# A change to a kernel

A Trainium2 kernel in Tile for eight cores. Each change is traced through the code before it is run; then its result is given, and at the end why.

## The inputs

From the reference program:

~~~python
kernel_name = 'mk_conv_seq_d1_conv_nchw256_4e88a3'
~~~

The reference program's inputs, by name, type and shape, before any split over the cores:

~~~text
x: bfloat16 [32, 256, 80, 80]
L0_conv_w1: bfloat16 [128, 256]
L0_conv_bn1_g: bfloat16 [128]
L0_conv_bn1_b: bfloat16 [128]
L0_conv_bn1_m: bfloat16 [128]
L0_conv_bn1_v: bfloat16 [128]
L0_conv_router_w: bfloat16 [4, 128]
L0_conv_router_b: bfloat16 [4]
L0_conv_ew: bfloat16 [4, 128, 128, 3, 3]
L0_conv_ebn_g: bfloat16 [4, 128]
L0_conv_ebn_b: bfloat16 [4, 128]
L0_conv_ebn_m: bfloat16 [4, 128]
L0_conv_ebn_v: bfloat16 [4, 128]
L0_conv_w3: bfloat16 [256, 128]
L0_conv_bn3_g: bfloat16 [256]
L0_conv_bn3_b: bfloat16 [256]
L0_conv_bn3_m: bfloat16 [256]
L0_conv_bn3_v: bfloat16 [256]
~~~

## The kernel

This version passes the check below.

~~~python
from concourse import bass, mybir
from concourse.libnrt import PhysicalAddress, get_dma_mask_from_physical, logical_to_physical_core_id
from concourse.masks import make_identity
BF = mybir.dt.bfloat16
F32 = mybir.dt.float32
ALU = mybir.AluOpType
ACTF = mybir.ActivationFunctionType
AX = mybir.AxisListType
NB = 4
T = 800
H2 = 400
TT = 100
NT = T // TT
NX = 8
ND = 6
UNITS = 33
AL = 2
E = 4
EPS = 0.001
P0 = "L0_conv_"
def input_shard_spec():
    return {}
def _pa(logical):
    return PhysicalAddress.from_phys(logical_to_physical_core_id(logical, 0))
def kernel(tc, ins, outs):
    nc = tc.nc
    out = outs[0]
    POOL = mybir.EngineType.Pool
    pid = nc.partition_id()
    is0 = pid == 0
    not0 = pid != 0
    oo = out[:].rearrange("b (h c) y x -> b c h (y x)", h=2)
    xx = ins["x"][:].rearrange("b (h c) y x -> b c h (y x)", h=2)
    with (
        tc.sbuf_pool(name="const", bufs=1) as cp,
        tc.sbuf_pool(name="slots", bufs=1) as sp,
        tc.sbuf_pool(name="xin", bufs=3) as xp,
        tc.sbuf_pool(name="work", bufs=2) as wp,
        tc.sbuf_pool(name="yes", bufs=5) as yp,
        tc.sbuf_pool(name="fin", bufs=3) as fp,
        tc.sbuf_pool(name="route", bufs=2) as rp,
        tc.psum_pool(name="mm", bufs=4) as pp,
    ):
        x0 = [sp.tile([128, 2 * H2], BF, name=f"x0{i}") for i in range(2)]
        xring = [sp.tile([128, 2 * T], BF, name=f"xr{i}") for i in range(NX)]
        slots = [sp.tile([128, 8, 2 * T], BF, name=f"slot{i}") for i in range(NB)]
        ident = cp.tile([128, 128], BF, name="ident")
        xgs, xis, parts, wds, yes, prs, fins = {}, {}, {}, {}, {}, {}, {}
        def place(u, r):
            return (0, r * T + u * H2, H2) if u < 2 else (u - 1, r * T, T)
        def ntok(u):
            return H2 if u < 2 else T
        def xtile(u):
            return x0[u][:] if u < 2 else xring[u % NX][:]
        def hv(ap, n):
            return ap[:, :2 * n].rearrange("p (h t) -> p h t", h=2)
        def jv(ap, n):
            return ap[:, :n].rearrange("p (j t) -> p j t", t=H2)
        def conv(u):
            n = ntok(u)
            nj = n // H2
            xt = hv(xtile(u), n)
            ps = pp.tile([128, 2, 512], F32, name="ps", tag="mm")
            for k in range(2):
                for j in range(nj):
                    nc.tensor.matmul(ps[:, j, :H2], lhsT=w1T[:, k, :], rhs=xt[:, k, j * H2:(j + 1) * H2], start=(k == 0), stop=(k == 1))
            xis[u] = xi = fp.tile([128, T], BF, name="xi")
            nc.scalar.activation(out=jv(xi, n), in_=ps[:, :nj, :H2], func=ACTF.Silu, scale=sc[:, 0:1], bias=sh[:, 0:1])
        def route_l(u):
            xi = xis[u]
            nt = ntok(u) // TT
            pl = pp.tile([128, NT, E], F32, name="pl", tag="mm")
            for t in range(nt):
                nc.tensor.matmul(pl[:TT, t, :], lhsT=xi[:, t * TT:(t + 1) * TT], rhs=rwT[:], start=True, stop=True)
            def small(name, *shape):
                return rp.tile([128, NT, *shape], F32, name=name)[:TT, :nt]
            L = small("L", E)
            nc.vector.tensor_tensor(out=L, in0=pl[:TT, :nt], in1=rbt[:TT, :nt], op=ALU.add)
            lj = L.unsqueeze(2).to_broadcast([TT, nt, E, E])
            le = L.unsqueeze(3).to_broadcast([TT, nt, E, E])
            gt = small("gt", E, E)
            eq = small("eq", E, E)
            nc.vector.tensor_tensor(out=eq, in0=lj, in1=le, op=ALU.is_equal)
            nc.vector.tensor_tensor(out=gt, in0=lj, in1=le, op=ALU.is_gt)
            nc.vector.tensor_tensor(out=eq, in0=eq, in1=tri[:TT, :nt], op=ALU.mult)
            nc.vector.tensor_tensor(out=gt, in0=gt, in1=eq, op=ALU.add)
            rank = small("rank", E)
            nc.vector.tensor_reduce(out=rank, in_=gt, axis=AX.X, op=ALU.add)
            mask = small("mask", E)
            parts[u] = L, rank, mask, small("ml", E), rp.tile([128, NT], F32, name="s2")[:TT, :nt], small("d", E)
        def route_m(u):
            L, rank, mask, ml, s2, d = parts[u]
            nt = ntok(u) // TT
            nc.vector.tensor_scalar(out=mask, in0=rank, scalar1=1.5, scalar2=None, op0=ALU.is_lt)
            nc.vector.tensor_tensor(out=ml, in0=mask, in1=L, op=ALU.mult)
            nc.vector.tensor_reduce(out=s2, in_=ml, axis=AX.X, op=ALU.add)
            nc.vector.scalar_tensor_tensor(out=d, in0=s2.unsqueeze(2).to_broadcast([TT, nt, E]), scalar=-0.5, in1=L, op0=ALU.mult, op1=ALU.add)
        def route_t(u):
            L, rank, mask, ml, s2, d = parts[u]
            nt = ntok(u) // TT
            nc.scalar.activation(out=d, in_=d, func=ACTF.Tanh)
            wds[u] = wd = rp.tile([128, NT, E], BF, name="wd")
            nc.vector.scalar_tensor_tensor(out=wd[:TT, :nt], in0=d, scalar=1.0, in1=mask, op0=ALU.add, op1=ALU.mult)
        def route(u):
            route_l(u)
            route_m(u)
            route_t(u)
        def expert(u, e):
            xi, n = xis[u], ntok(u)
            nj = n // H2
            pe_ = pp.tile([128, 2, 512], F32, name="pe_", tag="mm")
            for j in range(nj):
                nc.tensor.matmul(pe_[:, j, :H2], lhsT=ewT[:, e, :], rhs=xi[:, j * H2:(j + 1) * H2], start=True, stop=True)
            yes[u, e] = ye = yp.tile([128, T], BF, name="ye")
            nc.scalar.activation(out=jv(ye, n), in_=pe_[:, :nj, :H2], func=ACTF.Silu, scale=sc[:, 1 + e:2 + e], bias=sh[:, 1 + e:2 + e])
        def weigh(u, e):
            if e == 0:
                prs[u] = wp.tile([128, E, T], BF, name="pr")
            wd, ye, pr, n = wds[u], yes[u, e], prs[u], ntok(u)
            pb = pp.tile([128, 2, 512], F32, name="pb", tag="mm")
            for t in range(n // TT):
                j, q = divmod(t, NT // 2)
                nc.tensor.matmul(pb[:, j, q * TT:(q + 1) * TT], lhsT=wd[:TT, t, e:e + 1].to_broadcast([TT, 128]), rhs=ident[:TT, :TT], start=True, stop=True)
            nc.vector.tensor_tensor(out=jv(pr[:, e, :], n), in0=pb[:, :n // H2, :H2], in1=jv(ye, n), op=ALU.mult)
        def last(u, *hs):
            if 0 in hs:
                fins[u] = fp.tile([128, 2 * T], BF, name="fin")
            n = ntok(u)
            nj = n // H2
            pr, fin, xt = prs[u], hv(fins[u], n), hv(xtile(u), n)
            po = {h: pp.tile([128, 2, 512], F32, name="po", tag="mm") for h in hs}
            for e in range(E):
                for h in hs:
                    for j in range(nj):
                        nc.tensor.matmul(po[h][:, j, :H2], lhsT=w3T[:, h, :], rhs=pr[:, e, j * H2:(j + 1) * H2], start=(e == 0), stop=(e == E - 1))
            for h in hs:
                so = wp.tile([128, T], BF, name="so")
                nc.scalar.activation(out=jv(so, n), in_=po[h][:, :nj, :H2], func=ACTF.Silu, scale=sc[:, 5 + h:6 + h], bias=sh[:, 5 + h:6 + h])
                nc.vector.tensor_tensor(out=fin[:, h, :], in0=so[:, :n], in1=xt[:, h, :], op=ALU.add)
        def xsrc(u, r):
            b, c, n = place(u, r)
            return xx[b][:, :, c:c + n]
        def groups(u):
            if u < 2:
                return [((1, 2, 3), early[2 * u]), ((4, 5, 6, 7), early[2 * u + 1])]
            return [((1, 2, 3, 4, 5, 6, 7), recv[u % NB])]
        def send(u):
            s = u % NB
            n = ntok(u)
            slot, fin = slots[s], fins[u]
            helped = range(ND, UNITS)
            lx, sx = u + 6, u + NX - NB
            if lx in helped:
                xgs[lx] = xp.tile([128, 2 * T], BF, name="xg")
            for gi, (cores, sem) in enumerate(groups(u)):
                for arm in tc.SwitchCoreId([POOL], n=128):
                    r = arm.logical % 8
                    base = arm.logical - r
                    me = int(arm)
                    if r == 0:
                        if gi == 0 and NB <= u + AL < UNITS:
                            z = (u + AL) % NB
                            done = u + AL - NB
                            free = 0xFFFF
                            peers = []
                            for q in (4, 5, 6, 7, 1, 2, 3):
                                to = _pa(base + q)
                                bit = 1 << ((get_dma_mask_from_physical(me, to.phys) & free).bit_length() - 1)
                                free &= ~bit
                                peers.append((to, bit))
                            to, bit = peers[0]
                            cc.remote_sem_update(ack[z], pid=to.pnc, routing_id=to.rid, dma_engine_mask=bit, release=[slots[z][:]] + ([xtile(done)] if done >= 2 else []))
                            cc.remote_dma_fused([
                                bass.RemoteDMATransfer(dma_engine_mask=bit, srcs=[], dsts=[bass.Dst(None, rid=to.rid, pnc=to.pnc, write_sem=ack[z].sem)])
                                for to, bit in peers[1:]
                            ])
                        total = {q: bin(get_dma_mask_from_physical(_pa(base + q).phys, me)).count("1") for q in range(1, 8)}
                        if gi == 0 and sx in helped:
                            cc.wait_inc(xrecv[sx % NX], total[1 + sx % 7], acquire=[xtile(sx)])
                        cc.wait_inc(sem, sum(total[q] for q in cores), acquire=[slot[:, cores[0]:cores[-1] + 1, :2 * n]])
                    elif r in cores:
                        to = _pa(base)
                        mask = get_dma_mask_from_physical(me, to.phys)
                        if u >= NB:
                            cc.wait_inc(ack[s], 1, block_collective=True)
                        if sx in helped and r == 1 + sx % 7:
                            cc.remote_dma(xtile(sx), xgs[sx][:], remote_sem=xrecv[sx % NX], pid=to.pnc, routing_id=to.rid, dma_engine_mask=mask)
                        cc.remote_dma(slot[:, r, :2 * n], fin[:, :2 * n], remote_sem=sem, pid=to.pnc, routing_id=to.rid, dma_engine_mask=mask)
                        if lx in helped:
                            nc.gpsimd.dma_start(out=hv(xtile(lx), T), in_=xsrc(lx, r))
                            if r == 1 + lx % 7:
                                nc.gpsimd.dma_start(out=hv(xgs[lx], T), in_=xsrc(lx, 0))
                for r in ((0,) if gi == 0 else ()) + cores:
                    b, c, n = place(u, r)
                    src = hv(fin[:] if r == 0 else slot[:, r], n)
                    nc.sync.dma_start(out=oo[b][:, :, c:c + n], in_=src, cond=is0)
        with tc.collective(replica_groups=[list(range(8))], shared_outs=[s[:] for s in slots] + [x[:] for x in xring], sems=2 * NB + NX + 4) as cc:
            recv, ack, xrecv, early = cc.sems[:NB], cc.sems[NB:2 * NB], cc.sems[2 * NB:2 * NB + NX], cc.sems[2 * NB + NX:]
            def load(u):
                b, c, n = place(u, 0)
                nc.sync.dma_start(out=hv(xtile(u), n), in_=xx[b][:, :, bass.ds(pid * T + c, n)])
            w1r = cp.tile([128, 256], BF, name="w1r")
            vec1 = cp.tile([4, 128], BF, name="vec1")
            vece = cp.tile([16, 128], BF, name="vece")
            vec3 = cp.tile([8, 128], BF, name="vec3")
            rwr = cp.tile([4, 128], BF, name="rwr")
            rbb = cp.tile([128, E], BF, name="rbb")
            ewr = cp.tile([128, E, 1152], BF, name="ewr")
            w3r = cp.tile([128, 2, 128], BF, name="w3r")
            w1T = cp.tile([128, 2, 128], BF, name="w1T")
            rwT = cp.tile([128, E], BF, name="rwT")
            ewT = cp.tile([128, E, 128], BF, name="ewT")
            w3T = cp.tile([128, 2, 128], BF, name="w3T")
            vt = cp.tile([128, 28], F32, name="vt")
            sc = cp.tile([128, 7], F32, name="sc")
            sh = cp.tile([128, 7], F32, name="sh")
            var = cp.tile([128, 7], F32, name="var")
            half = cp.tile([128, 7], F32, name="half")
            rbt = cp.tile([128, NT, E], F32, name="rbt")
            tri = cp.tile([128, NT, E, E], F32, name="tri")
            warm = cp.tile([128, 1], F32, name="warm")
            def tr(dst, src, n, m, act=False):
                ps = pp.tile([128, 128], BF, name="tps", tag="mm")
                nc.tensor.transpose(ps[:m, :n], src, ident[:n, :n])
                if act:
                    nc.scalar.copy(dst, ps[:m, :n])
                else:
                    nc.vector.tensor_copy(dst, ps[:m, :n])
            def tr2(dst, src):
                ps = pp.tile([128, 2, 128], BF, name="tps2", tag="mm")
                for i in range(2):
                    nc.tensor.transpose(ps[:, i, :], src[i], ident[:])
                nc.scalar.copy(dst, ps[:])
            def tr_ew(e):
                tr2(ewT[:, e:e + 2, :], [ewr[:, e + i, :].rearrange("o (c k) -> o c k", k=9)[:, :, 4] for i in range(2)])
            def scales_a(o, n, base):
                s = slice(o, o + n)
                nc.vector.tensor_scalar(out=var[:, s], in0=vt[:, base + 3 * n:base + 4 * n], scalar1=EPS, scalar2=None, op0=ALU.add)
                nc.gpsimd.tensor_tensor(out=var[:, s], in0=var[:, s], in1=half[:, s], op=ALU.pow)
            def scales_b(o, n, base):
                s = slice(o, o + n)
                nc.vector.tensor_tensor(out=sc[:, s], in0=var[:, s], in1=vt[:, base:base + n], op=ALU.mult)
                nc.vector.tensor_tensor(out=sh[:, s], in0=sc[:, s], in1=vt[:, base + 2 * n:base + 3 * n], op=ALU.mult)
                nc.vector.tensor_tensor(out=sh[:, s], in0=vt[:, base + n:base + 2 * n], in1=sh[:, s], op=ALU.subtract)
            def spin(k):
                ps = pp.tile([128, 128], F32, name="spin", tag="mm")
                for _ in range(k):
                    nc.tensor.matmul(ps[:], lhsT=ident[:], rhs=ident[:], start=True, stop=True)
            ew = ins[P0 + "ew"][:]
            def load_ew(e):
                nc.sync.dma_start(out=ewr[:, e], in_=ew[e].rearrange("o c a b -> o (c a b)"))
            with tc.manual_schedule():
                nc.scalar.dma_start(out=w1r[:], in_=ins[P0 + "w1"][:])
                load(0)
                for i, n in ((3, "bn1_v"), (0, "bn1_g"), (2, "bn1_m")):
                    nc.scalar.dma_start(out=vec1[i:i + 1, :], in_=ins[P0 + n][:].unsqueeze(0))
                make_identity(nc, ident[:])
                nc.gpsimd.dma_start(out=vec1[1:2, :], in_=ins[P0 + "bn1_b"][:].unsqueeze(0))
                nc.gpsimd.dma_start(out=rwr[:], in_=ins[P0 + "router_w"][:])
                for i, n in ((3, "ebn_v"), (0, "ebn_g"), (2, "ebn_m"), (1, "ebn_b")):
                    nc.gpsimd.dma_start(out=vece[4 * i:4 * i + 4, :], in_=ins[P0 + n][:])
                nc.vector.memset(warm[:], 0.0)
                nc.scalar.activation(out=warm[:], in_=warm[:], func=ACTF.Silu)
                nc.sync.dma_start(out=rbb[:], in_=ins[P0 + "router_b"][:].unsqueeze(0).to_broadcast([128, E]))
                load_ew(0)
                load_ew(1)
                load(1)
                load_ew(2)
                load_ew(3)
                for i, n in enumerate(("bn3_g", "bn3_b", "bn3_m", "bn3_v")):
                    nc.sync.dma_start(out=vec3[2 * i:2 * i + 2, :], in_=ins[P0 + n][:].rearrange("(h c) -> h c", h=2))
                nc.sync.dma_start(out=w3r[:], in_=ins[P0 + "w3"][:].rearrange("(h o) c -> o h c", h=2))
                for u in range(2, ND):
                    load(u)
                nc.vector.memset(half[:], -0.5)
                nc.vector.memset(tri[:], 0.0)
                for e in range(1, E):
                    nc.vector.memset(tri[:, :, e, 0:e], 1.0)
                spin(6)
                for k in range(2):
                    tr(w1T[:, k, :], w1r[:, k * 128:(k + 1) * 128], 128, 128)
                spin(8)
                tr(vt[:, 0:4], vec1[:], 4, 128)
                scales_a(0, 1, 0)
                scales_b(0, 1, 0)
                conv(0)
                tr(rwT[:], rwr[:], 4, 128)
                nc.vector.tensor_copy(rbt[:], rbb[:].unsqueeze(1).to_broadcast([128, NT, E]))
                spin(8)
                tr(vt[:, 4:20], vece[:], 16, 128)
                scales_a(1, 4, 4)
                route_l(0)
                tr_ew(0)
                conv(1)
                scales_b(1, 4, 4)
                expert(0, 0)
                route_m(0)
                route_t(0)
                expert(0, 1)
                tr_ew(2)
                tr(vt[:, 20:28], vec3[:], 8, 128)
                scales_a(5, 2, 20)
                route_l(1)
                weigh(0, 0)
                expert(0, 2)
                weigh(0, 1)
                expert(0, 3)
                weigh(0, 2)
                weigh(0, 3)
                scales_b(5, 2, 20)
                nc.vector.tensor_scalar(out=sc[:, 5:7], in0=sc[:, 5:7], scalar1=0.5, scalar2=None, op0=ALU.mult)
                tr2(w3T[:], [w3r[:, h, :] for h in range(2)])
                expert(1, 0)
                route_m(1)
                last(0, 0, 1)
                for arm in tc.SwitchCoreId([POOL], n=128):
                    if arm.logical % 8 == 0:
                        cc.wait_entry_barrier(synchronizes=[k[:] for k in slots])
                send(0)
                route_t(1)
                expert(1, 1)
                expert(1, 2)
                weigh(1, 0)
                expert(1, 3)
                weigh(1, 1)
                conv(2)
                weigh(1, 2)
                weigh(1, 3)
                last(1, 0, 1)
                send(1)
                route_l(2)
                conv(3)
                expert(2, 0)
                route_m(2)
                expert(2, 1)
                route_t(2)
                weigh(2, 0)
                expert(2, 2)
                weigh(2, 1)
                route_l(3)
                conv(4)
                weigh(2, 2)
                expert(2, 3)
                route_m(3)
                weigh(2, 3)
                expert(3, 0)
                route_t(3)
                last(2, 0, 1)
                send(2)
            for u in range(3, UNITS):
                if u + 1 < UNITS:
                    route(u + 1)
                weigh(u, 0)
                expert(u, 1)
                if u > 3:
                    last(u - 1, 0)
                weigh(u, 1)
                expert(u, 2)
                if u > 3:
                    last(u - 1, 1)
                    send(u - 1)
                weigh(u, 2)
                expert(u, 3)
                if u + 2 < UNITS:
                    conv(u + 2)
                weigh(u, 3)
                if u + 1 < UNITS:
                    expert(u + 1, 0)
            last(UNITS - 1, 0)
            last(UNITS - 1, 1)
            send(UNITS - 1)
~~~

## The check

Each version is built for the chip and then run in the instruction-level simulator with its race detector on. The run must end, and the outputs must be finite and agree with the reference within bounds. A version can fail by a data race, a semaphore race, a deadlock, NaN or inf, wrong values, a read of memory that it has not written, or a refusal by the build. The simulator fills memory that was never written with NaN and refuses most reads of bytes that still belong to an earlier tile. Tile gives a tile its slot at its first write; tiles of one tag take their slots in the order in which the code first writes them, while other ready work may be reordered; a deadlock over slots is found when the kernel is built.

## Change 1, to the kernel above

~~~diff
--- before.py
+++ after.py
@@ -250,15 +250,14 @@
             def load_ew(e):
                 nc.sync.dma_start(out=ewr[:, e], in_=ew[e].rearrange("o c a b -> o (c a b)"))
             with tc.manual_schedule():
+                load(0)
+                for i, n in ((3, "bn1_v"), (0, "bn1_g"), (2, "bn1_m"), (1, "bn1_b")):
+                    nc.scalar.dma_start(out=vec1[i:i + 1, :], in_=ins[P0 + n][:].unsqueeze(0))
                 nc.scalar.dma_start(out=w1r[:], in_=ins[P0 + "w1"][:])
-                load(0)
-                for i, n in ((3, "bn1_v"), (0, "bn1_g"), (2, "bn1_m")):
-                    nc.scalar.dma_start(out=vec1[i:i + 1, :], in_=ins[P0 + n][:].unsqueeze(0))
                 make_identity(nc, ident[:])
-                nc.gpsimd.dma_start(out=vec1[1:2, :], in_=ins[P0 + "bn1_b"][:].unsqueeze(0))
                 nc.gpsimd.dma_start(out=rwr[:], in_=ins[P0 + "router_w"][:])
-                for i, n in ((3, "ebn_v"), (0, "ebn_g"), (2, "ebn_m"), (1, "ebn_b")):
-                    nc.gpsimd.dma_start(out=vece[4 * i:4 * i + 4, :], in_=ins[P0 + n][:])
+                for eng, i, n in ((nc.sync, 3, "ebn_v"), (nc.sync, 0, "ebn_g"), (nc.gpsimd, 2, "ebn_m"), (nc.gpsimd, 1, "ebn_b")):
+                    eng.dma_start(out=vece[4 * i:4 * i + 4, :], in_=ins[P0 + n][:])
                 nc.vector.memset(warm[:], 0.0)
                 nc.scalar.activation(out=warm[:], in_=warm[:], func=ACTF.Silu)
                 nc.sync.dma_start(out=rbb[:], in_=ins[P0 + "router_b"][:].unsqueeze(0).to_broadcast([128, E]))
@@ -276,35 +275,37 @@
                 nc.vector.memset(tri[:], 0.0)
                 for e in range(1, E):
                     nc.vector.memset(tri[:, :, e, 0:e], 1.0)
-                spin(6)
+                spin(18)
+                tr(vt[:, 0:4], vec1[:], 4, 128)
                 for k in range(2):
                     tr(w1T[:, k, :], w1r[:, k * 128:(k + 1) * 128], 128, 128)
-                spin(8)
-                tr(vt[:, 0:4], vec1[:], 4, 128)
                 scales_a(0, 1, 0)
+                conv(0)
                 scales_b(0, 1, 0)
-                conv(0)
                 tr(rwT[:], rwr[:], 4, 128)
                 nc.vector.tensor_copy(rbt[:], rbb[:].unsqueeze(1).to_broadcast([128, NT, E]))
-                spin(8)
                 tr(vt[:, 4:20], vece[:], 16, 128)
                 scales_a(1, 4, 4)
+                spin(6)
                 route_l(0)
+                scales_b(1, 4, 4)
+                spin(6)
                 tr_ew(0)
+                spin(4)
+                expert(0, 0)
                 conv(1)
-                scales_b(1, 4, 4)
-                expert(0, 0)
                 route_m(0)
                 route_t(0)
                 expert(0, 1)
+                spin(4)
                 tr_ew(2)
                 tr(vt[:, 20:28], vec3[:], 8, 128)
                 scales_a(5, 2, 20)
-                route_l(1)
                 weigh(0, 0)
                 expert(0, 2)
                 weigh(0, 1)
                 expert(0, 3)
+                route_l(1)
                 weigh(0, 2)
                 weigh(0, 3)
                 scales_b(5, 2, 20)
@@ -329,24 +330,24 @@
                 last(1, 0, 1)
                 send(1)
                 route_l(2)
+                expert(2, 0)
+                expert(2, 1)
+                route_m(2)
+                route_t(2)
                 conv(3)
-                expert(2, 0)
-                route_m(2)
-                expert(2, 1)
-                route_t(2)
                 weigh(2, 0)
                 expert(2, 2)
                 weigh(2, 1)
+                expert(2, 3)
+                weigh(2, 2)
                 route_l(3)
                 conv(4)
-                weigh(2, 2)
-                expert(2, 3)
-                route_m(3)
                 weigh(2, 3)
                 expert(3, 0)
-                route_t(3)
                 last(2, 0, 1)
                 send(2)
+                route_m(3)
+                route_t(3)
             for u in range(3, UNITS):
                 if u + 1 < UNITS:
                     route(u + 1)
~~~

### Trace

1. The diff, hunk by hunk.
 - Loads: `load(0)` moves above the `w1r` load. The `bn1_b` row of `vec1` moves from gpsimd to scalar. Rows 12..15 and 0..3 of `vece` move from gpsimd to sync.
 - Prologue, first part: `spin(6)` and `spin(8)` become `spin(18)`. The `vt[:, 0:4]` transpose moves ahead of the `w1T` transposes. `conv(0)` moves ahead of `scales_b(0, 1, 0)`.
 - Prologue, second part: `scales_b(1, 4, 4)` moves up behind `route_l(0)`. `expert(0, 0)` moves ahead of `conv(1)`. Four spins of 6, 6, 4 and 4 are placed and the old `spin(8)` goes. `route_l(1)` moves behind `expert(0, 3)`. Buffers: `sc`, `sh`, `vt`, `var`, tag `mm`, `rp` tags.
 - Unit 2 and 3: `expert(2, 0)` and `expert(2, 1)` go ahead of `route_m(2)` and `conv(3)`, `expert(2, 3)` ahead of `route_l(3)`, and `route_m(3)`, `route_t(3)` behind `send(2)`. Tags `ye`, `xi`, `wd`, `mm`.

2. Loads. Who writes `vec1[1:2, :]` before `tr(vt[:, 0:4], vec1[:], 4, 128)`? The scalar loop now names i = 3, 0, 2, 1, so all four rows are written. `vece[4 * i:4 * i + 4, :]` takes i = 3, 0 on sync and 2, 1 on gpsimd: rows 12..15, 0..3, 8..11, 4..7, disjoint and covering 16. The source and destination are both bf16 as before, so no cast is put on a hardware queue; the Trainium skill's DMA page ties casts to GpSimd, and `w1r` on scalar shows these inputs need none. Two queues give no order between their DMAs, but the reader is one transpose whose dependencies Tile records on every writer. This closes.

3. Transposes and spins. `spin(18)` reads `ident`, written by `make_identity` earlier in the code. It writes one `mm` tile with 18 matmuls, each `start=True, stop=True`, into [128, 128] F32 = 512 bytes, inside one bank. Nothing reads that tile. `tr` of `vec1` writes `ps[:128, :4]` and copies it to `vt[:, 0:4]`. `w1T` follows, before `conv(0)` reads it. The new spins, of 6, 6, 4 and 4, have the same shape. Each takes an `mm` slot and releases it after its own matmuls, so none can hold a slot against a later tile.

4. `scales_a(0, 1, 0)`: s = 0:1, base 0. It reads `vt[:, 3:4]`, written by the transpose, and `half[:, 0:1]`, written by `nc.vector.memset(half[:], -0.5)`. It writes `var[:, 0:1]` only. It touches neither `sc` nor `sh`.

5. `conv(0)` now comes next. n = ntok(0) = 400, nj = 1. The matmuls for k = 0, 1 read `w1T[:, k, :]` and `x0[0]`, both written. Then `nc.scalar.activation(out=jv(xi, n), in_=ps[:, :nj, :H2], func=ACTF.Silu, scale=sc[:, 0:1], bias=sh[:, 0:1])`. Who has written `sc[:, 0:1]` and `sh[:, 0:1]`? The candidates are listed in code order. `sc` is created by `cp.tile([128, 7], F32, name="sc")`, with no memset. Its writers are `scales_b`, and `nc.vector.tensor_scalar(out=sc[:, 5:7], ...)` far below. The first call of `scales_b` in the new order is `scales_b(0, 1, 0)`, on the line after `conv(0)`. So there is no earlier writer of column 0 in `sc`; for `sh` the sole writers are the last two lines of `scales_b`, also later.

6. Could the scheduler bring the writer ahead of the reader? Dependencies are recorded from the access history in the order the code traces instructions. At the activation that history holds no write to `sc` or `sh`, so there is no read-after-write edge. The later `nc.vector.tensor_tensor(out=sc[:, s], in0=var[:, s], ...)` is a write after a read: it is made to wait for the activation. The order is thus fixed the wrong way round. The Trainium skill's page on ScalarE says scale and bias as [128,1] pointer operands feed the affine before the lookup, so every one of the 128 partitions consumes these bytes. They are the simulator's fill, never written. The `const` pool tile also gets its slot at its first write, which stands behind this read, so the read names bytes that hold nothing of this tile.

7. The other moved reads. `route_l(0)` reads `xi` of unit 0, `rwT`, `rbt` and `tri`, all written earlier in code. `scales_b(1, 4, 4)` now precedes `expert(0, 0)`, which reads `sc[:, 1:2]`: written. `tr_ew(0)` still precedes `expert(0, 0)` and `expert(0, 1)`; `tr_ew(2)` still precedes `expert(0, 2)`. `conv(1)` reads `sc[:, 0:1]` after its write. `route_l(1)` still follows `conv(1)` and precedes `route_m(1)`. These close.

8. Units 2 and 3. `ye` has 5 slots: (2,0), (2,1), (2,2), (2,3), then (3,0) makes five; `weigh(2, 0)` frees the first before `expert(2, 2)`. The `xi` tag has 3 slots: units 2, 3 and 4 are live at `conv(4)`, and unit 1's readers are past. `wd` of unit 2 is made in `route_t(2)` before `weigh(2, 0)`; `wd` of unit 3 in `route_t(3)` before the loop's `weigh(3, 0)`. For `rp` with 2 slots, `mask` of unit 3 is first written in `route_m(3)`, after unit 2's last read in `route_t(2)`. `send(2)` reads none of these. No cycle appears here.

9. Semaphores: `send(u)` and its waits are unchanged and still called in the order 0, 1, 2, 3; no added line increments or waits on `recv`, `ack`, `xrecv` or `early`.

10. Weighing. One fault stands, and it is met on every schedule: the first `Silu` of `conv(0)` reads `sc[:, 0:1]` and `sh[:, 0:1]` before any instruction has written them. NaN in `xi` would be the consequence if the read were let through, but the read itself comes first. A build refusal of a read from a tile without a slot is possible and describes the same fault. The forecast is a failure by a read of memory never written.

Verdict before the run: it reads memory that it has not written, or goes out of bounds (chance of passing: 3 in 100).

### Result

The version read memory that it had not written, or went out of bounds.

~~~text
concourse.bass_interp.WorkerFailure: Worker process crashed during simulation: 1 (exit code 1), 2 (exit code 1), 3 (exit code 1), 4 (exit code 1), 5 (exit code 1), 6 (exit code 1), 7 (exit code 1), 8 (exit code 1)
Worker 1 raised RuntimeError: Attempt to read data for sbuf tensor sh_157 (id: 35) accessed memory that's uninitialized
(The other workers' errors are in this exception's `raised`, and on stderr.)
~~~

## Trying a fix

Steps 5 and 6 found it: `sh_157` is `sh`, the bias operand of the `conv(0)` activation, read on all eight workers before `scales_b(0, 1, 0)`. The repair must place that call before `conv(0)`; its vector instructions leave the TensorE order of the change intact.

~~~diff
--- before.py
+++ after.py
@@ -281,6 +281,6 @@
                     tr(w1T[:, k, :], w1r[:, k * 128:(k + 1) * 128], 128, 128)
                 scales_a(0, 1, 0)
+                scales_b(0, 1, 0)
                 conv(0)
-                scales_b(0, 1, 0)
                 tr(rwT[:], rwr[:], 4, 128)
                 nc.vector.tensor_copy(rbt[:], rbb[:].unsqueeze(1).to_broadcast([128, NT, E]))
~~~

Column 0 of `sc` and `sh` is now written before `conv(0)` reads it, and columns 1 to 4 are written before `expert(0, 0)`. The swap adds no tile and no semaphore. The remaining risk is a second fault behind the first, in the reordered experts and routes; the counts of five `ye`, three `xi` and two `wd` slots suffice in the written order, so a pass is likely. Chance of passing: 93 in 100.

The patched version passed the check.

The run confirms that the kernel passes with the swap, the rest of change 1 kept; the patched version was not run on a chip. The patch cures the fault and changes no engine's own order, since `conv` issues nothing on VectorE and `scales_b` nothing elsewhere. The call could also stand inside `conv`, before its activation. The cause's "on all eight workers" overreads: all eight crashed, but the message gives only worker 1's read.

## Why change 1 failed

The deciding rule is from the message: an activation's read of a `bias` operand in uninitialized SBUF, here `sh`, is refused. Before the change, `scales_b(0, 1, 0)` stood ahead of `conv(0)`, so the activation had a writer to depend on.

A chip would be harmed as well (not run): the Trainium skill's ScalarE page gives `out = func(scale * in + bias)`, with pointer operands read per partition, so unit 0's `xi` would be computed from whatever bytes SBUF held.

The trace in hindsight. Step 5 decided it, and step 6 showed that no dependency could bring the writer forward. Step 8 is false where it says that units 2, 3 and 4 are live in tag `xi` at `conv(4)`: the last reader of unit 2's `xi`, `expert(2, 3)`, now stands before `conv(4)`, so only unit 3's is still to be read beside the new one. Step 8's finding of no cycle is unaffected. The result settles step 10's doubt: the build accepted the kernel and the simulator refused the read. The patched version, which keeps the moved loads, the spins and the new order of units 2 and 3, passed, so for the simulator the doubts on those are closed as well.

To carry over. When a consumer is moved ahead of a helper call, list every writer of each operand it reads, the per-partition `scale` and `bias` included, and confirm that one stands earlier in the code; a dependency tracker can only order a read after writes already traced.
